# First raw version of the relational GNN layer with residual and layernorm: per-edge gather, per-relation matmul, in-tile duplicate merge and scatter, with hand-written semaphores

A Trainium2 kernel in raw Bass, reviewed for correctness before it was run.

## The reference

~~~python
import numpy as np
import jax
import jax.numpy as jnp
def _softmax(x, axis=-1):
    return jax.nn.softmax(x, axis=axis)
def _gelu(x):
    return jax.nn.gelu(x, approximate=True)
def _silu(x):
    return jax.nn.silu(x)
def _sigmoid(x):
    return jax.nn.sigmoid(x)
def _layernorm(x, axis=-1, eps=1e-05):
    m = jnp.mean(x, axis=axis, keepdims=True)
    v = jnp.var(x, axis=axis, keepdims=True)
    return (x - m) / jnp.sqrt(v + eps)
def _scatter_add(tgt, idx, src, axis=0):
    return tgt.at[idx].add(src)
def _segment_sum(src, seg, n):
    return jax.ops.segment_sum(src, seg, n)
kernel_name = 'mk_gnn_resnorm_d1_gnn_r8_3a8f78'
def setup_inputs(seed: int=0):
    np.random.seed(seed)
    _w = jnp.asarray
    def _rec_inputs():
        import jax
        import jax.numpy as jnp
        _gk = jax.random.key(seed)
        x = -8.776e-05 + 1 * jax.random.normal(jax.random.fold_in(_gk, 1), (6250, 256), jnp.float32)
        _s = jax.random.randint(jax.random.fold_in(_gk, 2), (100000,), 0, 6250, jnp.int32)
        _d = jax.random.randint(jax.random.fold_in(_gk, 3), (100000,), 0, 6250, jnp.int32)
        _loop = jnp.arange(6250, dtype=jnp.int32)
        src = jnp.concatenate([_s, _d, _loop])
        dst = jnp.concatenate([_d, _s, _loop])
        _o = jnp.argsort(dst, stable=True)
        src = src[_o]
        dst = dst[_o]
        edge_type_16 = jax.random.randint(jax.random.fold_in(_gk, 12), (206250,), 0, 16, jnp.int32)
        edge_weight1 = jax.random.uniform(jax.random.fold_in(_gk, 13), (206250, 1), jnp.float32, 0.0, 0.999998)
        return (x, src, dst, edge_type_16, edge_weight1)
    x, src, dst, edge_type_16, edge_weight1 = _rec_inputs()
    def _L0_gnn_setup():
        import jax, jax.numpy as jnp
        import numpy as np
        N_NODES = 2500
        N_EDGES = 40000
        NUM_RELS = 16
        IN_FEAT = 256
        OUT_FEAT = 256
        key = jax.random.key(seed)
        k_h, k_w, k_n, k_s, k_d, k_r = jax.random.split(key, 6)
        h = jax.random.normal(k_h, (N_NODES, IN_FEAT), dtype=jnp.float32)
        weight = jax.random.normal(k_w, (NUM_RELS, IN_FEAT, OUT_FEAT), dtype=jnp.float32)
        norm = jax.random.uniform(k_n, (N_EDGES, 1), dtype=jnp.float32)
        src = jax.random.randint(k_s, (N_EDGES,), 0, N_NODES, dtype=jnp.int32)
        dst = jax.random.randint(k_d, (N_EDGES,), 0, N_NODES, dtype=jnp.int32)
        rel_type = jax.random.randint(k_r, (N_EDGES,), 0, NUM_RELS, dtype=jnp.int32)
        return {'h': h, 'weight': weight, 'norm': norm, 'src': src, 'dst': dst, 'rel_type': rel_type}
    _L0_gnn_all = _L0_gnn_setup()
    _L0_gnn_in = {k: v for k, v in _L0_gnn_all.items() if k in ('weight',)}
    del _L0_gnn_all
    return {'x': x, 'src': src, 'dst': dst, 'edge_type_16': edge_type_16, 'edge_weight1': edge_weight1, 'L0_gnn_weight': _L0_gnn_in['weight']}
def reference(x, src, dst, edge_type_16, edge_weight1, L0_gnn_weight):
    import jax
    import jax.numpy as jnp
    def _L0_gnn_ref(h, weight, norm, src, dst, rel_type):
        import jax, jax.numpy as jnp
        import numpy as np
        N_NODES = 2500
        N_EDGES = 40000
        NUM_RELS = 16
        IN_FEAT = 256
        OUT_FEAT = 256
        transformed = jnp.einsum('ni,rio->rno', h, weight)
        msg = transformed[rel_type, src] * norm
        out = jax.ops.segment_sum(msg, dst, num_segments=h.shape[0])
        return out
    x = _layernorm(x + _L0_gnn_ref(x, L0_gnn_weight, edge_weight1, src, dst, edge_type_16), axis=-1)
    return x
_drawn_inputs = setup_inputs
def setup_inputs(seed=0):
    import zlib
    import numpy as np
    out = dict(_drawn_inputs(seed))
    spreads = {}
    factors = {}
    for name, (base, spread) in spreads.items():
        noise = np.random.default_rng([zlib.crc32(name.encode()), seed]).standard_normal(out[name].shape)
        drawn = base * np.exp(spread * noise) if base else spread * noise
        out[name] = jnp.asarray(drawn.astype(out[name].dtype))
    for name, factor in factors.items():
        out[name] = (out[name] * factor).astype(out[name].dtype)
    return out
~~~

## The kernel

A first version; none has passed the check yet.

The kernel seeds a DRAM accumulator with x, so the residual is already in place. It then walks 1650 tiles of 125 edges. Each tile gathers source rows, scales them by the edge weight, multiplies by all 16 relation matrices, and keeps the right product with a one-hot mask. An equality matrix, matmul'd against the messages, sums edges that share a destination. Only the first edge of each group writes back, because the others get an out-of-range index. A last pass over 50 row tiles applies layernorm with bn_stats and writes the output.

~~~python
from contextlib import ExitStack
import concourse.bass as bass
from concourse import mybir
ALU = mybir.AluOpType
ACT = mybir.ActivationFunctionType
F32 = mybir.dt.float32
I32 = mybir.dt.int32
P = 128
EPS = 1e-5
def build(nc, x, src, dst, rel, norm, weight, out):
    N, F = x.shape
    E = src.shape[0]
    R = weight.shape[0]
    KH = F // P
    ET = 125
    NT = E // ET
    NR = 125
    NN = N // NR
    assert NT * ET == E and NN * NR == N and KH * P == F
    acc = nc.dram_tensor("acc", [N, F], F32, kind="Internal").ap()
    with ExitStack() as ctx:
        def sb(name, shape, dt=F32):
            return ctx.enter_context(nc.sbuf_tensor(name, shape, dt))
        def sem(name):
            return ctx.enter_context(nc.semaphore(name))
        w_sb = sb("w_sb", [P, R, KH, F])
        ident = sb("ident", [P, P])
        earlier = sb("earlier", [P, P])
        rel_iota = sb("rel_iota", [P, R])
        eps_col = sb("eps_col", [P, 1])
        g_src = sb("g_src", [P, 1], I32)
        g_dst = sb("g_dst", [P, 1], I32)
        g_rel = sb("g_rel", [P, 1], I32)
        g_norm = sb("g_norm", [P, 1])
        g_dstf = sb("g_dstf", [P, 1])
        g_relf = sb("g_relf", [P, 1])
        g_dstw = sb("g_dstw", [P, P])
        g_rows = sb("g_rows", [P, F])
        g_cur = sb("g_cur", [P, F])
        g_msg = sb("g_msg", [P, F])
        g_msgT = sb("g_msgT", [P, KH, P])
        g_mask = sb("g_mask", [P, R])
        g_y = sb("g_y", [P, F])
        g_eq = sb("g_eq", [P, P])
        g_dup = sb("g_dup", [P, P])
        g_ndup = sb("g_ndup", [P, 1])
        g_to = sb("g_to", [P, 1])
        g_toi = sb("g_toi", [P, 1], I32)
        n_stat = sb("n_stat", [P, 6])
        n_mv = sb("n_mv", [P, 2])
        n_std = sb("n_std", [P, 1])
        n_rstd = sb("n_rstd", [P, 1])
        n_out = sb("n_out", [P, F])
        ps_t = ctx.enter_context(nc.psum_tensor("ps_t", [P, KH, P], F32))
        ps_d = ctx.enter_context(nc.psum_tensor("ps_d", [P, P], F32))
        ps_r = ctx.enter_context(nc.psum_tensor("ps_r", [P, 2, F * 2], F32))
        ps_s = ctx.enter_context(nc.psum_tensor("ps_s", [P, F], F32))
        s_w = sem("s_w")
        s_const = sem("s_const")
        s_acc = sem("s_acc")
        s_start = sem("s_start")
        s_meta = sem("s_meta")
        s_row = sem("s_row")
        s_cur = sem("s_cur")
        s_msg = sem("s_msg")
        s_tp = sem("s_tp")
        s_tc = sem("s_tc")
        s_rel = sem("s_rel")
        s_relu = sem("s_relu")
        s_sum = sem("s_sum")
        s_upd = sem("s_upd")
        s_store = sem("s_store")
        s_v = sem("s_v")
        s_nin = sem("s_nin")
        s_nstd = sem("s_nstd")
        s_nvar = sem("s_nvar")
        s_nout = sem("s_nout")
        s_nst = sem("s_nst")
        s_free = sem("s_free")
        s_tick = sem("s_tick")
        block = ctx.enter_context(nc.Block())
        G = slice(0, ET)
        @block.sync
        def _(sp):
            sp.dma_start(acc, x).then_inc(s_acc, 16)
            sp.dma_start(w_sb[:, :, :, :], weight.rearrange("r (k p) n -> p r k n", p=P)).then_inc(s_w, 16)
            sp.wait_ge(s_start, 1)
            sp.wait_ge(s_acc, 16)
            with sp.Fori(0, NT) as i:
                sp.wait_ge(s_free, i + 1)
                at = bass.ds(i * ET, ET)
                sp.dma_start(g_src[G, :], src[at].rearrange("(p a) -> p a", a=1)).then_inc(s_meta, 16)
                sp.dma_start(g_dst[G, :], dst[at].rearrange("(p a) -> p a", a=1)).then_inc(s_meta, 16)
                sp.dma_start(g_rel[G, :], rel[at].rearrange("(p a) -> p a", a=1)).then_inc(s_meta, 16)
                sp.dma_start(g_norm[G, :], norm[at, :]).then_inc(s_meta, 16)
            sp.wait_ge(s_free, NT + 1)
            with sp.Fori(0, NN) as t:
                sp.dma_start(g_rows[0:NR, :], acc[bass.ds(t * NR, NR), :]).then_inc(s_nin, 16)
                sp.wait_ge(s_nout, t + 1)
                sp.dma_start(out[bass.ds(t * NR, NR), :], n_out[0:NR, :]).then_inc(s_nst, 16)
                sp.wait_ge(s_nst, t * 16 + 16)
        @block.gpsimd
        def _(pool):
            pool.memset(ident[:, :], 0.0).then_inc(s_const, 1)
            pool.memset(earlier[:, :], 1.0).then_inc(s_const, 1)
            pool.memset(eps_col[:, :], EPS).then_inc(s_const, 1)
            pool.iota(rel_iota[:, :], [[1, R]], base=0, channel_multiplier=0,
                      allow_small_or_imprecise_dtypes=True).then_inc(s_const, 1)
            pool.wait_ge(s_const, 4)
            pool.affine_select(out=ident[:, :], in_=ident[:, :], compare_op=ALU.not_equal, fill=1.0,
                               base=0, pattern=[[-1, P]], channel_multiplier=1).then_inc(s_const, 1)
            pool.affine_select(out=earlier[:, :], in_=earlier[:, :], compare_op=ALU.is_gt, fill=0.0,
                               base=0, pattern=[[-1, P]], channel_multiplier=1).then_inc(s_const, 1)
            pool.wait_ge(s_const, 6)
            pool.sem_inc(s_free, 1)
            pool.sem_inc(s_start, 1)
            pool.wait_ge(s_acc, 16)
            last_row = pool.to_reg(N - 1)
            with pool.Fori(0, NT) as i:
                pool.wait_ge(s_meta, i * 64 + 64)
                pool.sem_inc(s_tick, 1)
                pool.indirect_dma_start(g_rows[G, :], None, x, bass.IndirectOffsetOnAxis(ap=g_src[G, :], axis=0),
                                        bounds_check=last_row, oob_is_err=False).then_inc(s_row, 16)
                pool.indirect_dma_start(g_cur[G, :], None, acc, bass.IndirectOffsetOnAxis(ap=g_dst[G, :], axis=0),
                                        bounds_check=last_row, oob_is_err=False).then_inc(s_cur, 16)
                pool.wait_ge(s_upd, i + 1)
                pool.sem_inc(s_tick, 1)
                pool.indirect_dma_start(acc, bass.IndirectOffsetOnAxis(ap=g_toi[G, :], axis=0), g_cur[G, :], None,
                                        bounds_check=last_row, oob_is_err=False).then_inc(s_store, 16)
                pool.wait_ge(s_store, i * 16 + 16)
                pool.sem_inc(s_free, 1)
        @block.vector
        def _(dve):
            dve.wait_ge(s_const, 6)
            with dve.Fori(0, NT) as i:
                n = 0
                c = i * 11
                def done(ins):
                    ins.then_inc(s_v, 1)
                dve.wait_ge(s_meta, i * 64 + 64)
                done(dve.tensor_copy(g_dstf[G, :], g_dst[G, :]))
                done(dve.tensor_copy(g_relf[G, :], g_rel[G, :]))
                dve.wait_ge(s_v, c + 2)
                done(dve.tensor_scalar(g_mask[G, :], rel_iota[G, :], g_relf[G, :], None, ALU.is_equal))
                done(dve.tensor_scalar(g_dstw[G, 0:ET], ident[G, 0:ET], 0.0, g_dstf[G, :], ALU.mult, ALU.add))
                dve.wait_ge(s_row, i * 16 + 16)
                done(dve.tensor_scalar(g_msg[G, :], g_rows[G, :], g_norm[G, :], None, ALU.mult))
                dve.wait_ge(s_tp, i * 3 + 3)
                done(dve.tensor_scalar(g_eq[G, 0:ET], ps_d[G, 0:ET], g_dstf[G, :], None, ALU.is_equal))
                dve.wait_ge(s_v, c + 6)
                done(dve.tensor_tensor(g_dup[G, 0:ET], g_eq[G, 0:ET], earlier[G, 0:ET], ALU.mult))
                dve.wait_ge(s_v, c + 7)
                done(dve.reduce_sum(g_ndup[G, :], g_dup[G, 0:ET], axis=mybir.AxisListType.X))
                dve.wait_ge(s_v, c + 8)
                done(dve.scalar_tensor_tensor(out=g_to[G, :], in0=g_ndup[G, :], scalar=float(2 ** 16), in1=g_dstf[G, :],
                                              op0=ALU.mult, op1=ALU.add))
                dve.wait_ge(s_v, c + 9)
                done(dve.tensor_copy(g_toi[G, :], g_to[G, :]))
                for r in range(R):
                    dve.wait_ge(s_rel, i * R + r + 1)
                    if r == 0:
                        dve.tensor_scalar(g_y[G, :], ps_r[G, r % 2, 0:F], g_mask[G, r:r + 1], None,
                                          ALU.mult).then_inc(s_relu, 1)
                    else:
                        dve.wait_ge(s_relu, i * R + r)
                        dve.scalar_tensor_tensor(out=g_y[G, :], in0=ps_r[G, r % 2, 0:F], scalar=g_mask[G, r:r + 1],
                                                 in1=g_y[G, :], op0=ALU.mult, op1=ALU.add).then_inc(s_relu, 1)
                dve.wait_ge(s_sum, i + 1)
                dve.wait_ge(s_cur, i * 16 + 16)
                done(dve.tensor_tensor(g_cur[G, :], g_cur[G, :], ps_s[G, :], ALU.add))
                dve.wait_ge(s_v, c + 11)
                dve.sem_inc(s_upd, 1)
            L = slice(0, NR)
            with dve.Fori(0, NN) as t:
                dve.wait_ge(s_nin, t * 16 + 16)
                c = NT * 11 + t * 4
                dve.bn_stats(n_stat[L, :], g_rows[L, :]).then_inc(s_v, 1)
                dve.wait_ge(s_v, c + 1)
                dve.sem_inc(s_tick, 1)
                dve.bn_aggr(n_mv[L, :], n_stat[L, :]).then_inc(s_v, 1)
                dve.wait_ge(s_v, c + 2)
                dve.sem_inc(s_nvar, 1)
                dve.wait_ge(s_nstd, t + 1)
                dve.reciprocal(n_rstd[L, :], n_std[L, :]).then_inc(s_v, 1)
                dve.wait_ge(s_v, c + 3)
                dve.tensor_scalar(n_out[L, :], g_rows[L, :], n_mv[L, 0:1], n_rstd[L, :],
                                  ALU.subtract, ALU.mult).then_inc(s_v, 1)
                dve.wait_ge(s_v, c + 4)
                dve.sem_inc(s_nout, 1)
        @block.scalar
        def _(act):
            act.wait_ge(s_const, 6)
            with act.Fori(0, NT) as i:
                act.wait_ge(s_tp, i * 3 + 2)
                act.activation(g_msgT[:, :, 0:ET], ps_t[:, :, 0:ET], ACT.Copy).then_inc(s_tc, 1)
            with act.Fori(0, NN) as t:
                act.wait_ge(s_nvar, t + 1)
                act.activation(n_std[0:NR, :], n_mv[0:NR, 1:2], ACT.Sqrt, bias=eps_col[0:NR, :]).then_inc(s_nstd, 1)
        @block.tensor
        def _(pe):
            pe.wait_ge(s_w, 16)
            pe.wait_ge(s_const, 6)
            with pe.Fori(0, NT) as i:
                pe.wait_ge(s_v, i * 11 + 5)
                for k in range(KH):
                    pe.transpose(ps_t[:, k, 0:ET], g_msg[G, k * P:(k + 1) * P], ident[G, 0:ET]).then_inc(s_tp, 1)
                pe.transpose(ps_d[G, 0:ET], g_dstw[G, 0:ET], ident[G, 0:ET]).then_inc(s_tp, 1)
                pe.wait_ge(s_tc, i + 1)
                for r in range(R):
                    if r >= 2:
                        pe.wait_ge(s_relu, i * R + r - 1)
                    for k in range(KH):
                        ins = pe.matmul(ps_r[G, r % 2, 0:F], g_msgT[:, k, 0:ET], w_sb[:, r, k, :],
                                        start=k == 0, stop=k == KH - 1)
                    ins.then_inc(s_rel, 1)
                pe.wait_ge(s_relu, i * R + R)
                pe.matmul(ps_s[G, :], g_eq[G, 0:ET], g_y[G, :], start=True, stop=True).then_inc(s_sum, 1)
_INS = ["x", "src", "dst", "edge_type_16", "edge_weight1", "L0_gnn_weight"]
def kernel(**inputs):
    import numpy as np
    import concourse.bacc as bacc
    from concourse.bass_utils import run_bass_kernel_spmd
    nc = bacc.Bacc("TRN2", target_bir_lowering=False, num_devices=1)
    arrays, args = {}, []
    for name in _INS:
        a = np.ascontiguousarray(inputs[name])
        arrays[f"in_{name}"] = a
        args.append(nc.dram_tensor(f"in_{name}", a.shape, mybir.dt.from_np(a.dtype), kind="ExternalInput").ap())
    out = nc.dram_tensor("out", inputs["x"].shape, F32, kind="ExternalOutput").ap()
    build(nc, *args, out)
    return run_bass_kernel_spmd(nc, [arrays], core_ids=[0]).results[0]["out"]
~~~

## The check

The check is the build for the chip, then a run in the instruction-level simulator with its race detector on. The run must end, and the outputs must be finite and agree with the reference within bounds. The ways it can end:

A. it passes
B. a data race: two accesses to the same memory (SBUF, PSUM or DRAM) that nothing orders, a PSUM bank conflict among them
C. a semaphore race: a wait that different increments can meet, or an increment or clear that is not ordered with a wait and can change what the wait sees
D. deadlock or hang: instructions wait on each other for ever, whether the build finds the cycle, the simulator stops, or the run times out
E. NaN or inf turns up in an output or on the way
F. wrong values: finite, but they differ from the reference by more than the check allows
G. a read of memory that was never written or still holds another tile's data, or an access out of bounds
H. the build refuses the kernel: no space, an operand or instruction that the hardware rules do not allow, or a check of the builder such as low-precision accumulation
I. the chip stops the program with an error

## The review, before the run

**Sizes.** 206250 = 1650·125 and 6250 = 50·125, so no tail exists. `w_sb` takes 32 KiB per partition and everything else is small. The matmul shapes fit: [128,125] against [128,256] gives [125,256], which is 1 KiB.

**Cross-trip reuse.** SP reloads metadata after `sp.wait_ge(s_free, i + 1)`. Pool raises `s_free` after waiting on `s_upd` and `s_store`. DVE raises `s_upd` after it has waited on `s_row`, `s_cur`, `s_sum` and `c + 11`. So `g_src`, `g_dst`, `g_rel`, `g_norm`, `g_rows`, `g_cur` and `g_toi` are all idle by then. Four DMAs share `s_meta`, but each wait asks for the full 64 per trip and no later trip can start early.

**s_v.** Ten `done` calls run through `g_toi` and the `g_cur` add is the eleventh, matching `c = i * 11`. PE's `i * 11 + 5` covers `g_dstw` (4) and `g_msg` (5). Every dependent DVE pair has a wait between producer and consumer. The norm phase continues at `NT * 11 + t * 4` with four increments.

**s_tp.** Two transposes into `ps_t` and one into `ps_d` make three per trip. ACT waits for +2 and DVE for +3. PE rewrites `ps_t` only after it passed `s_tc`. It rewrites `ps_d` only after next-trip `s_v`, which lies beyond the compare.

**s_rel and s_relu.** There are 16 of each per trip. For r ≥ 2 PE waits for `i * R + r - 1`, meaning the DVE read of r-2 in the same bank is done. DVE waits for `i * R + r` before it updates `g_y` in place. PE waits for `i * R + R` before `ps_s`. That also orders `g_eq`, because DVE passed `c + 9` before its first `s_relu` increment.

**PSUM.** `ps_r` is [P, 2, 512], so its halves sit one bank apart. ACT reads `ps_t` while PE writes `ps_d`, and DVE may read `ps_d` at the same time. This is safe only if each psum tensor starts in its own bank. Byte packing would put `ps_t` and `ps_d` together and start `ps_r` at byte 1536, across a bank edge. The five tensors would need five of eight banks, which fits. The k pair uses `start` and `stop` correctly and no other group opens in that bank.

**DRAM.** The gather of `acc` follows `s_acc` in trip 0 and the previous `s_store` afterwards. The scatter follows `s_cur` through DVE and `s_upd`. The norm phase reads `acc` after `s_free` reaches `NT + 1`.

**Duplicates.** `earlier[p,f]` is 1 for f < p, so `g_ndup` is 0 only for the first edge of a group. Others get at least 65536, above `last_row` = 6249, and are dropped. The largest index is 124·65536 + 6249 = 8132713, below 2^24, so fp32 is exact. In-range indices are unique, as the Trainium skill's DMA page demands of a scatter.

**Uninitialised reads.** All reads of the per-tile buffers stay within `G` or 0:ET. `g_msgT` is filled on all 128 partitions for columns 0:125.

**Numerics.** Everything is fp32. The variance is a population variance, eps is added before the square root, and VectorE does the reciprocal.

**Deadlock.** Trip 0 starts from Pool's `s_free` and `s_start`. The PE, ACT and DVE chain has no cycle. Norm hand-offs use one count per tile.

**Builder.** DVE takes at most one PSUM tensor input per instruction. All operands start at partition 0. Many waits use loop-dependent values, and `s_tick` increments take the waits ahead of the indirect DMAs and `bn_aggr`. Nothing waits on `s_tick`.

**Least trust.** First is bank placement of the small psum tensors. Next is the `s_meta` count, which ends at 1650·64 = 105600, above 16 bits, while the other large counts stay at or below 26400. Builder acceptance of register waits and simulation time over 1650 trips are smaller doubts.

Chances: A 0.61, B 0.07, C 0.04, D 0.07, E 0.01, F 0.04, G 0.02, H 0.12, I 0.02.

Forecast: A.

## The result

The version passed the check.

## Why

The pass agrees with the counts in the code. No earlier version and no run with a part left out is shown, so every slip named below is reasoning and was not run.

**The read-modify-write of `acc`.** `dst` is sorted and averages 206250 / 6250 = 33 edges per node, so a group is often split between neighbouring tiles. Trip i+1 must therefore gather what trip i scattered. Pool runs `pool.wait_ge(s_store, i * 16 + 16)` before `pool.sem_inc(s_free, 1)`. SP waits for `s_free` before it loads the next indices, and Pool gathers only after those arrive. Without the `s_store` wait, a gather could race the scatter and lose a partial sum.

**Duplicates inside a tile.** `earlier` keeps 1 where p - f > 0, so the first edge of each group has `g_ndup` 0 and its index is `dst` itself. Every other edge gets at least 65536, above `last_row` = 6249, and is dropped because of `oob_is_err=False`. Had `compare_op=ALU.is_gt` been `is_ge`, the diagonal would count. Every index would then be out of range and `acc` would stay at x. With a factor of 2^12, a duplicate of node 100 would become 4196, a valid row, and would be written there.

`g_eq` is symmetric. Using it as the stationary operand therefore gives every member of a group the whole group's sum, and the first edge has all it needs.

**The two `ps_r` halves.** At relation r, PE waits for `i * R + r - 1`, which means the DVE read of r-2 in the same half is complete. At the next trip's r = 0 and 1, the earlier `pe.wait_ge(s_relu, i * R + R)` covers relations 14 and 15. At r ≥ 2, waiting for one count less would let a matmul overwrite a half still being read.

**Same-engine dependencies on DVE.** The Trainium skill, "VectorE: DVE Perf Modes", says program order does not make a read after a write safe on that engine. Each dependent pair here has a wait between producer and consumer. `g_dstf` and `g_relf` are covered by `c + 2`, and the chain from `g_eq` to `g_toi` by `c + 6` to `c + 9`. `g_y` is covered by `s_relu`, and `g_toi` and `g_cur` by `c + 11` before `s_upd`. There are exactly eleven increments per trip, so `c = i * 11` stays in step.

**Reuse of `g_msgT`.** ACT rewrites it in trip i+1 after new transposes. Those need new metadata, which needs `s_free`, `s_upd` and `s_sum` of trip i. The `s_sum` matmul follows all matmuls that read `g_msgT`.

**Norm phase.** SP enters at `s_free` = 1650 + 1, so every scatter has landed. Before it reloads `g_rows`, SP waits for `s_nout`, raised after DVE's last read of `g_rows`, and for `s_nst`. DVE can rewrite `n_out` only after that reload, so a single buffer of each is enough.

**Not settled.** The PSUM addresses are not shown. No semaphore keeps ACT's read of `ps_t` apart from PE's write of `ps_d`. The pass fits separate banks but does not display them. The role of `s_tick`, on which nothing waits, is not shown either. The `s_meta` total of 105600 was accepted, but no tool text says why.

## On a chip

The Trainium skill, "PSUM — Partial Sum Buffer", says that two engines on one bank and quadrant at once raise a hardware error, so the unordered use of `ps_t` and `ps_d`, and the overlapped use of the two `ps_r` halves by PE and DVE, rest on a bank placement that is not shown. Nothing shown tells whether a hardware semaphore can count to the 105600 that `s_meta` reaches. No run on a chip is shown.

## The review in hindsight

The forecast was right. What decided it was the closed loop through `s_free`: the review showed that in each trip Pool raises it after `s_upd` and `s_store`, and that DVE raises `s_upd` only after `s_row`, `s_cur`, `s_sum` and `c + 11`. That settles nearly every cross-trip hazard at once. The duplicate arithmetic (65536 against 6249, largest index 8132713) settled the scatter.

Two places were thinner than the rest. The list of reused buffers leaves out `g_msg`, `g_dstw`, `g_eq` and `g_y`, which DVE writes and PE reads, and `g_msgT`, which ACT writes and PE reads. All are safe by the same chain, but they cross engines and deserved a line. The norm phase got "Norm hand-offs use one count per tile" without naming the `s_nout` wait that protects `g_rows` and the `s_nst` wait that protects `n_out`.

The doubt about PSUM packing was reasonable, since the code gives shapes and no addresses. The review speaks of five PSUM tensors there; the code has four, and `ps_r` needs two of the five banks. The pass shows that no conflict was reported.

## What to carry to other kernels

When a loop keeps single buffers and gathers and scatters one DRAM tensor, look for the one semaphore that starts the next trip and check that its increment comes after every reader and the scatter's completion. For duplicate suppression by out-of-range index, check at least these points: the first member must map to its true row, the smallest dropped index must exceed the bound, and the indices kept must be exact in the arithmetic that forms them and must be unique. Where two engines use different small PSUM tensors with no wait between them, establish which banks they occupy.
